# A change to a kernel

A Trainium2 kernel in raw Bass. Each change is traced through the code before it is run; then its result is given, and at the end why.

## The inputs

From the reference program:

~~~python
kernel_name = 'mk_perceiver_d1_seqx_r4_c975f2'
~~~

The reference program's inputs, by name, type and shape:

~~~text
x: float32 [1, 256, 256]
ctx_1024: float32 [1, 4096, 256]
L0_attn_w_attn: float32 [768, 256]
L0_attn_w_proj: float32 [256, 256]
L0_ffn_Wg: float32 [8, 256]
L0_ffn_W1: float32 [8, 512, 256]
L0_ffn_W2: float32 [8, 256, 512]
L0_ffn_W3: float32 [8, 512, 256]
~~~

## The kernel

This version passes the check below. Parts that the changes do not touch are left out, as marked.

~~~python
from contextlib import ExitStack
import concourse.bass as bass
import concourse.mybir as mybir
FP32 = mybir.dt.float32
FP32R = mybir.dt.float32r
BF16 = mybir.dt.bfloat16
ALU = mybir.AluOpType
ACT = mybir.ActivationFunctionType
AX = mybir.AxisListType
P = 128
T, C, S = 256, 256, 4096
TB, KC = T // P, C // P
CH = 512
NCH = S // CH
# ... lines 15 to 19 left out
E, H, CAP = 8, 512, 32
KH = H // P
EG = E // 4
EPS = 1e-5
MASKED = -1e30
TAKEN = -3e38
SLOPE8 = [2.0 ** (-0.5 * (e + 1)) for e in range(HPT)]
KBUF = 5
VC = C + 2
# ... lines 29 to 37 stand in the diff
    es = ExitStack()
    with es:
        arena_bytes = 212736
        arena = es.enter_context(nc.sbuf_tensor("arena", [P, arena_bytes // 4], FP32))
        base = nc.sbuf_base - arena_bytes
        place_at = [base]
        def at(name, shape, dtype, offset):
            return nc.alloc_sbuf_tensor_at(name, shape, dtype, offset=offset)
        def region(size):
# ... lines 47 to 62 left out
        def sem(name):
            return es.enter_context(nc.semaphore(name))
        x_sb = sb("x_sb", [P, TB, C])
        xn = sb("xn", [P, TB, C])
        xnT = sb("xnT", [P, KC, T])
        q_hi = sb("q_hi", [P, KC, T], FP32R)
        q_lo = sb("q_lo", [P, KC, T], FP32R)
# ... lines 70 to 77 left out
        q_scale = sb("q_scale", [P, 2])
# ... lines 79 to 85 left out
        rel = sb("rel", [P, 2, 2 * P])
# ... lines 87 to 90 left out
        tilemax = sb("tilemax", [P, TB, NCH])
# ... lines 92 to 94 left out
        nmax = sb("nmax", [P, NU0 + NU1, 4])
# ... lines 96 to 104 left out
        work = sb("work", [E, T])
        top = sb("top", [E, CAP])
        negtop = sb("negtop", [E, 1])
        expd = sb("expd", [E, T])
# ... lines 109 to 112 left out
        k_raw = [at(f"k_raw{j}", [P, KC, CH], FP32, k_region + 8192 * j) for j in range(KBUF)]
        k_lo = [at(f"k_lo{j}", [P, KC, CH], FP32R, k_region + 8192 * j) for j in range(KBUF)]
        k_hi = [at(f"k_hi{j}", [P, KC, CH], FP32R, k_region + 8192 * j + 4096) for j in range(KBUF)]
        wdn_sb = at("wdn_sb", [P, E, KH, C], FP32, k_region)
        after_keys = [k_region + E * KH * C * 4]
        y_T = inside(after_keys, "y_T", [P, NO, T])
        r_T = inside(after_keys, "r_T", [P, NO, T])
        qM = inside(after_keys, "qM", [P, 2, 2, T])
        v_region = region(NCH * NT * (C + VC) * 4)
        v_raw = at("v_raw", [P, NCH, NT, C], FP32, v_region)
        v_lo = at("v_lo", [P, NCH, NT, C], FP32R, v_region)
        v_hi = at("v_hi", [P, NCH, NT, VC], FP32R, v_region + NCH * NT * C * 4)
        wup_sb = at("wup_sb", [P, E, 2, KC, H], FP32, v_region)
        s_region = [region(NCH * CH * 4) for _ in range(TB)]
        sS = [at(f"sS{b}", [P, NCH, CH], FP32, s_region[b]) for b in range(TB)]
        after_s0 = [s_region[0]]
        aprobsT = inside(after_s0, "aprobsT", [P, 2, 4, 3, P])
        k_plain = inside(after_s0, "k_plain", [P, 2, T])
# ... lines 131 to 134 left out
        xg_T = inside(after_s1, "xg_T", [P, KC, E * CAP])
        act = inside(after_s1, "act", [P, EG, H])
        h_T = inside(after_s1, "h_T", [P, EG, KH, P])
        y_e = inside(after_s1, "y_e", [P, EG, C])
        xn_hi, xn_lo = (q[:, :, :].rearrange("p k t -> p (k t)").rearrange("p (b c) -> p b c", b=TB)
                        for q in (q_hi, q_lo))
        onehot = p_hi[:, 0].rearrange("p n q -> p (n q)").rearrange("p (b n) -> p b n", b=TB)
        banks = [es.enter_context(nc.psum_tensor(f"bank{i}", [P, 512], FP32)) for i in range(8)]
        s_bank, t_bank, o_bank = banks[0:4], banks[4:6], banks[6:8]
# ... lines 144 to 151 stand in the diff
        y_bank = [[banks[1], banks[2]], [banks[2], banks[3]]]
# ... lines 153 to 159 stand in the diff
        work_ps, place_ps, weight_ps = (banks[i][:, 0:TB * E] for i in (1, 4, 5))
        xg_ps = [banks[3][:, 0:E * CAP], banks[2][:, 0:E * CAP]]
        scatter_ps = banks[0][:, :].rearrange("p (g b t) -> p g b t", g=EG, b=TB)
        up_ps = [[banks[4], banks[5]], [banks[6], banks[7]]]
        hT_ps = [banks[1], banks[0]]
        down_ps = [banks[2][:, 0:C], [banks[3][:, 0:P], banks[2][:, 0:P]]]
        moe_ps = [[banks[4 + 2 * h + b][:, 0:P] for b in range(TB)] for h in range(2)]
        x_loaded = sem("x_loaded")
        k_first_loaded = [sem(f"k_first{k}_loaded") for k in range(KC)]
        k_loaded = [sem(f"k{i}_loaded") for i in range(1, NCH)]
        v_loaded = [sem(f"v{i}_loaded") for i in range(NCH)]
# ... lines 171 to 181 left out
        rel_ready = sem("rel_ready")
        rel16_ready = sem("rel16_ready")
# ... lines 184 to 195 left out
        k_hi_ready = sem("k_hi_ready")
        k_lo_halves = sem("k_lo_halves")
        k_lo_ready = sem("k_lo_ready")
# ... lines 199 to 205 left out
        p_hi_ready = sem("p_hi_ready")
        p_lo_ready = sem("p_lo_ready")
        values_done = sem("values_done")
        xn1_ready = sem("xn1_ready")
        xn1T_in_psum = sem("xn1T_in_psum")
        xn1T_ready = sem("xn1T_ready")
        k_in_psum = sem("k_in_psum")
        q_in_psum = sem("q_in_psum")
        v_in_psum = sem("v_in_psum")
# ... lines 215 to 220 stand in the diff
        aprobs_ready = sem("aprobs_ready")
        aprobsT_in_psum = sem("aprobsT_in_psum")
        aprobsT0_ready = sem("aprobsT0_ready")
        aprobsT1_dve = sem("aprobsT1_dve")
        aprobsT1_act = sem("aprobsT1_act")
        last_head0_in_psum = sem("last_head0_in_psum")
        last_head1_in_psum = sem("last_head1_in_psum")
        last_head0_ready = sem("last_head0_ready")
        last_head1_ready = sem("last_head1_ready")
# ... lines 230 to 232 left out
        y_T_ready = [sem(f"y_T{b}_ready") for b in range(TB)]
        proj_ready = sem("proj_ready")
        projected = sem("projected")
        x2_ready = sem("x2_ready")
        wg_mean_in_psum = sem("wg_mean_in_psum")
        wg_ready = sem("wg_ready")
        x2T_in_psum = sem("x2T_in_psum")
# ... lines 240 to 275 left out
        def unit_no(b, n):
            return n + NU0 * b
# ... lines 278 to 284 left out
        def last_unit_to(s):
            heads, _ = heads_of(1, NU1 - 1)
            g, j = heads[s] // 4, heads[s] % 4
            return aprobsT[:, g % 2, j, 1:3], at_bank[1][1 - s][:, 0:2 * P].rearrange("p (m q) -> p m q", m=2)
        def copies_before(n):
            by_act = sum(m in ACT_COPIES for m in range(n + 1))
            return n + 1 - by_act, by_act
        block = es.enter_context(nc.Block())
        @block.sync
        def _(sync):
            def load_k(i):
                sync.dma_start(k_raw[i % KBUF][:, :, :], ctx_t[i]).then_inc(k_loaded[i - 1], 16)
            def load_v(i):
                sync.dma_start(v_raw[:, i], ctx_v[i]).then_inc(v_loaded[i], 16)
            sync.dma_start(x_sb[:, :, :], x).then_inc(x_loaded, 16)
            for k in range(KC):
                sync.dma_start(k_raw[0][:, k], ctx_t[0, :, k]).then_inc(k_first_loaded[k], 16)
# ... lines 302 to 305 left out
            for i in range(KBUF, NCH):
# ... lines 307 to 309 left out
            for i in range(NCH - 2, NCH):
# ... lines 311 to 316 left out
            sync.wait_ge(values_done, TB * NCH)
# ... lines 318 to 325 left out
        def _(pool):
# ... lines 327 to 332 left out
            nc.gpsimd.iota(rel[:, 0], pattern=[[1, 2 * P]], base=-P, channel_multiplier=-1,
# ... lines 334 to 338 left out
            nc.gpsimd.affine_select(out=rel[:, 0], in_=rel[:, 0], compare_op=ALU.is_ge, fill=MASKED, base=P,
                                    pattern=[[-1, 2 * P]], channel_multiplier=1).then_inc(rel_ready, 1)
# ... lines 341 to 343 left out
            nc.gpsimd.memset(centre[:, :], -1.0 / C).then_inc(centre_ready, 1)
            nc.gpsimd.iota(slot_no[:, :], pattern=[[2, CAP]], base=1, channel_multiplier=0,
                           allow_small_or_imprecise_dtypes=True).then_inc(consts_ready, 1)
            pool.wait_ge(const_step, 3)
            nc.gpsimd.affine_select(out=headscale[:, :], in_=headscale[:, :], compare_op=ALU.is_ge, fill=0.0,
                                    base=HD - 1, pattern=[[HD, HPT]],
                                    channel_multiplier=-1).then_inc(consts_ready, 1)
            def rstd_of(n, b):
# ... lines 352 to 359 stand in the diff
                pool.wait_ge(v_hi_ready, i + 1)
                nc.gpsimd.tensor_tensor(v_lo[:, i], v_raw[:, i], v_hi[:, i, :, 0:C].bitcast(FP32),
                                        ALU.subtract).then_inc(v_lo_ready, 1)
# ... lines 363 to 369 stand in the diff
            nc.gpsimd.memset(vpad[:, :, :], 0.0).then_inc(vzero_ready, 1)
            for b in range(TB):
                rstd_of(1, b)
            nc.gpsimd.memset(two[:, :], 2.0).then_inc(ahead_step, 1)
            pool.wait_ge(ahead_step, 1)
            nc.gpsimd.affine_select(out=ahead[:, :], in_=two[:, :], compare_op=ALU.is_ge, fill=0.0, base=-1,
                                    pattern=[[1, P]], channel_multiplier=-1).then_inc(ahead_step, 1)
            pool.wait_ge(ahead_step, 2)
            nc.gpsimd.affine_select(out=ahead[:, :], in_=ahead[:, :], compare_op=ALU.not_equal, fill=1.0, base=0,
# ... lines 379 to 384 stand in the diff
            pool.wait_ge(xn_hi_ready, 1)
            nc.gpsimd.tensor_tensor(xn_lo, xn[:, :, :], xn_hi.bitcast(FP32), ALU.subtract).then_inc(xn_lo_ready, 1)
            pool.wait_ge(pw_ready, 1)
            for b in range(TB):
                pool.wait_ge(onehot_ready, b + 1)
                nc.gpsimd.tensor_tensor(weighted[:, b].rearrange("p (e j) -> p e j", j=CAP),
                                        onehot[:, b].rearrange("p (e j) -> p e j", j=CAP).bitcast(FP32),
                                        pw[:, b * E:(b + 1) * E].unsqueeze(2).to_broadcast([P, E, CAP]),
                                        ALU.mult).then_inc(weighted_ready, 1)
        @block.vector
        def _(dve):
# ... lines 396 to 400 left out
            def mean_of(b):
                step(nc.vector.bn_stats(stats[:, b], x_sb[:, b]))
# ... lines 403 to 406 left out
            def norm_apply(n, b, ready):
                dve.wait_ge(rstd_ready, TB * n + b + 1)
                nc.vector.tensor_scalar(xn[:, b], x_sb[:, b], meanvar[:, b, 0:1], rstd[:, b:b + 1], ALU.subtract,
                                        ALU.mult).then_inc(ready, 1)
            dve.wait_ge(x_loaded, 16)
            for b in range(TB):
                mean_of(b)
                nc.vector.tensor_scalar(xn[:, b], x_sb[:, b], meanvar[:, b, 0:1], None,
                                        ALU.subtract).then_inc(xc_ready, 1)
            for b in range(TB):
                variance_of(b)
            def split_k_half(i, k):
                dve.wait_ge(k_hi_ready, KC * i + k + 1)
                nc.vector.tensor_tensor(k_lo[i][:, k], k_raw[i][:, k], k_hi[i][:, k].bitcast(FP32),
                                        ALU.subtract).then_inc(k_lo_halves, 1)
            def queries_lo(b):
                dve.wait_ge(q_hi_ready, b + 1)
                cols = slice(b * P, (b + 1) * P)
                nc.vector.tensor_tensor(q_lo[:, :, cols], ln0_ps[b], q_hi[:, :, cols].bitcast(FP32),
                                        ALU.subtract).then_inc(q_lo_ready, 1)
            split_k_half(0, 0)
            queries_lo(0)
            split_k_half(0, 1)
            queries_lo(1)
            def keep_scores(n):
                i, b = TILES[n]
                dve.wait_ge(scores_in_psum, n + 1)
                nc.vector.tensor_scalar(sS[b][:, i], s_bank[n % 4][:, :], 1.0, None, ALU.mult, ALU.max,
                                        accum_out=tilemax[:, b, i:i + 1]).then_inc(scores_kept, 1)
            def shift_of(b):
                dve.wait_ge(scores_kept, LAST_TILE[b] + 1)
                step(nc.vector.tensor_reduce(rowmax[:, b:b + 1], tilemax[:, b], AX.X, ALU.max))
                nc.vector.tensor_scalar(shift[:, b:b + 1], rowmax[:, b:b + 1], rstd[:, b:b + 1], -1.0,
                                        ALU.mult, ALU.mult).then_inc(shift_ready, 1)
            def lo_of(n):
                dve.wait_ge(p_hi_ready, n + 1)
                nc.vector.tensor_tensor(p_lo[:, n % 2].rearrange("p n q -> p (n q)"), t_bank[n % 2][:, :],
                                        p_hi[:, n % 2].rearrange("p n q -> p (n q)").bitcast(FP32),
                                        ALU.subtract).then_inc(p_lo_ready, 1)
            keep_scores(0)
            split_k_half(1, 0)
            split_k_half(1, 1)
# ... lines 449 to 457 left out
            step(nc.vector.tensor_reduce(q_scale[:, :], headscale[:, :].rearrange("p (r u) -> p u r", u=2), AX.X,
# ... lines 459 to 461 left out
            def add_attention(b):
                dve.wait_ge(values_done, NCH * (b + 1))
                step(nc.vector.reciprocal(rdenom[:, b:b + 1], o_bank[b][:, C:C + 1]))
                step(nc.vector.scalar_tensor_tensor(x_sb[:, b], o_bank[b][:, 0:C], rdenom[:, b:b + 1], x_sb[:, b],
                                                    ALU.mult, ALU.add))
                mean_of(b)
                variance_of(b)
            def odd_queries():
                dve.wait_ge(q_in_psum, 1)
                nc.vector.tensor_scalar(qM[:, :, 1, 0:P], q_ps, q_scale[:, 1:2], None,
                                        ALU.mult).then_inc(q_odd_ready, 1)
# ... lines 473 to 482 stand in the diff
                dve.wait_ge(ascores_ready[b], 1 if b == 0 or n < 4 else 2)
                if e >= 3:
                    dve.wait_ge(aprobs_ready, e - 2)
                for s, h in enumerate(heads):
                    m, r, u = h // HPT, h % HPT // 2, h % 2
                    col = (2 * m + u) * P if b == 0 else u * 2 * P
                    last = nc.vector.tensor_tensor_reduce(
                        out=biased[:, e % 3, s * keys:(s + 1) * keys], in0=as_bank[b][r][:, col:col + keys],
                        in1=rel[:, m, 2 * P - keys:], scale=-SLOPE8[h % HPT], scalar=-MASKED, op0=ALU.add,
                        op1=ALU.min, accum_out=nmax[:, e, s:s + 1])
                last.then_inc(biased_ready, 1)
            def copy_transposed(b, n, ready):
                dve.wait_ge(aprobsT_in_psum, unit_no(b, n) + 1)
                g = heads_of(b, n)[0][0] // 4
                if g >= 2:
                    dve.wait_ge(y_in_psum[b], g - 1)
                nc.vector.tensor_copy(*transposed_to(b, n)).then_inc(ready, 1)
            def spread_sums(o, b):
                dve.wait_ge(aprobs_ready, 2 * o + 2 if b == 0 else NU0 + 4 * o + 4)
                step(nc.vector.reciprocal(rsum[:, o, b], asum[:, o, b].rearrange("p j u -> p (j u)")))
                nc.vector.tensor_copy(rwide[:, o, b], rsum[:, o, b].unsqueeze(2).to_broadcast(
                    [P, HPT, HD])).then_inc(rwide_ready[b], 1)
# ... lines 505 to 507 left out
            def normalize_y(o, b):
                cols = slice(b * P, (b + 1) * P)
                dve.wait_ge(y_in_psum[b], 2 * o + 2)
                nc.vector.tensor_tensor(y_T[:, o, cols], y_ps[b][o], r_T[:, o, cols], ALU.mult).then_inc(
                    y_T_ready[b], 1)
            def add_projected(b):
                dve.wait_ge(proj_ready, b + 1)
                nc.vector.tensor_tensor(x_sb[:, b], proj_ps[b], x_sb[:, b], ALU.add).then_inc(x2_ready, 1)
            def norm_of_projected(b):
                dve.wait_ge(x2_ready, b + 1)
                mean_of(b)
                variance_of(b)
            def scale_logits(b):
                dve.wait_ge(logits_in_psum, b + 1)
                dve.wait_ge(rstd_ready, 2 * TB + b + 1)
                nc.vector.tensor_scalar(logits[:, b], logits_ps[b], rstd[:, b:b + 1], None, ALU.mult).then_inc(
# ... lines 524 to 531 left out
            dve.wait_ge(rel16_ready, 1)
            bias_unit(0, 0)
            lo_of(13)
            bias_unit(0, 1)
            lo_of(14)
            bias_unit(0, 2)
            lo_of(15)
            bias_unit(0, 3)
            copy_transposed(0, 0, aprobsT0_ready)
            add_attention(1)
            copy_transposed(0, 1, aprobsT0_ready)
            norm_apply(1, 1, xn1_ready)
            dve.wait_ge(wg_mean_in_psum, 1)
            nc.vector.tensor_tensor(wg_centred[:, :, :], wg_mean_ps.unsqueeze(1).to_broadcast([P, KC, E]),
# ... lines 546 to 583 stand in the diff
                scale_logits(b)
            dve.wait_ge(router_in_psum, TB)
            for r in range(CAP // 8):
                best = top[:, 8 * r:8 * r + 8]
                left = router_ps if r == 0 else work[:, :]
                nc.vector.max(best, left).then_inc(best_ready, 1)
                dve.wait_ge(best_ready, r + 1)
                nc.vector.match_replace(out=work[:, :], in_to_replace=best, in_values=left,
                                        imm_value=TAKEN).then_inc(round_ready, 1)
# ... lines 593 to 598 left out
            for b in range(TB):
                dve.wait_ge(place_in_psum, 1)
                nc.vector.tensor_tensor(onehot[:, b].rearrange("p (e j) -> p e j", j=CAP),
                                        place_ps[:, b * E:(b + 1) * E].unsqueeze(2).to_broadcast([P, E, CAP]),
                                        slot_no[:, :].unsqueeze(1).to_broadcast([P, E, CAP]),
# ... lines 604 to 606 left out
            for g in range(EG):
                dve.wait_ge(silu_ready, g + 1)
                dve.wait_ge(up_in_psum, g + 1)
                nc.vector.tensor_tensor(act[:, g], up_ps[g][1][:, :], act[:, g], ALU.mult).then_inc(act_ready, 1)
            dve.wait_ge(down_in_psum, 1)
            nc.vector.tensor_copy(y_e[:, 0], down_ps[0]).then_inc(y_e_ready, 1)
            for h in range(2):
# ... lines 614 to 616 left out
                for b in range(TB):
                    dve.wait_ge(moe_in_psum, TB * h + b + 1)
                    nc.vector.tensor_tensor(x_out[:, b, cols], moe_ps[h][b], x_sb[:, b, cols], ALU.add).then_inc(
                        x_final, 1)
        @block.scalar
        def _(scalar):
            def split_k(i):
                scalar.wait_ge(k_loaded[i - 1], 16)
                nc.scalar.activation(k_hi[i % KBUF][:, :, :], k_raw[i % KBUF][:, :, :], ACT.Copy).then_inc(k_hi_ready, 1)
            def split_v(i):
                scalar.wait_ge(v_loaded[i], 16)
                nc.scalar.activation(v_hi[:, i, :, 0:C], v_raw[:, i], ACT.Copy).then_inc(v_hi_ready, 1)
            def first_half(k):
                scalar.wait_ge(k_first_loaded[k], 16)
                nc.scalar.activation(k_hi[0][:, k], k_raw[0][:, k], ACT.Copy).then_inc(k_hi_ready, 1)
            def queries_hi(b):
                scalar.wait_ge(qT_in_psum, b + 1)
                nc.scalar.activation(q_hi[:, :, b * P:(b + 1) * P], ln0_ps[b], ACT.Copy).then_inc(q_hi_ready, 1)
            first_half(0)
# ... lines 636 to 652 stand in the diff
                nc.scalar.activation(sS[b][:, i], sS[b][:, i], ACT.Exp, bias=shift[:, b:b + 1],
                                     scale=rstd[:, b:b + 1]).then_inc(probs_ready[b], 1)
            def hi_of(n):
                scalar.wait_ge(probsT_in_psum, n + 1)
                if n >= 2:
                    scalar.wait_ge(values_done, n - 1)
                nc.scalar.activation(p_hi[:, n % 2].rearrange("p n q -> p (n q)"), t_bank[n % 2][:, :],
                                     ACT.Copy).then_inc(p_hi_ready, 1)
            exps(0, 0)
            exps(1, 0)
            for n in range(8):
                hi_of(n)
                if n + 2 < NCH:
                    exps(n + 2, 0)
                if n in (2, 4):
                    exps(n // 2 - 1, 1)
                if n >= 6:
                    exps(2 * n - 10, 1)
                    exps(2 * n - 9, 1)
            def norm1_T(b):
                scalar.wait_ge(xn1T_in_psum, b + 1)
                nc.scalar.activation(xnT[:, :, b * P:(b + 1) * P], ln1_ps[b], ACT.Copy).then_inc(xn1T_ready, 1)
            def even_queries_and_keys():
                scalar.wait_ge(q_odd_ready, 1)
# ... lines 677 to 688 stand in the diff
                    scalar.wait_ge(vzero_ready, 1)
                nc.scalar.activation(v_slots[b], v_ps[b].rearrange("p (u m d) -> p u m d", u=2, d=HD),
                                     ACT.Copy).then_inc(vpad_ready, 1)
            def exp_heads(b, n, first, end):
                heads, keys = heads_of(b, n)
                e = unit_no(b, n)
                if first == 0:
                    scalar.wait_ge(biased_ready, e + 1)
                    if e >= 3:
                        scalar.wait_ge(aprobsT_in_psum, e - 2)
                for s in range(first, end):
                    g, j = heads[s] // 4, heads[s] % 4
                    last = nc.scalar.activation(aprobs[:, e % 3, s * keys:(s + 1) * keys],
                                                biased[:, e % 3, s * keys:(s + 1) * keys], ACT.Exp,
                                                bias=nmax[:, e, s:s + 1], scale=-1.0,
# ... lines 704 to 706 left out
            def copy_transposed(n):
                scalar.wait_ge(aprobsT_in_psum, unit_no(1, n) + 1)
                g = n // 2
                if g >= 2:
                    scalar.wait_ge(y_in_psum[1], g - 1)
                to, source = transposed_to(1, n)
                nc.scalar.activation(to, source, ACT.Copy).then_inc(aprobsT1_act, 1)
# ... lines 714 to 721 left out
            hi_of(12)
            copy_v(0)
            hi_of(13)
            exp_heads(0, 0, 0, 3)
            hi_of(14)
            exp_heads(0, 0, 3, 4)
            exp_heads(0, 1, 0, 2)
            hi_of(15)
            exp_heads(0, 1, 2, 4)
# ... lines 731 to 747 stand in the diff
            scalar.wait_ge(xn2_ready, TB)
            nc.scalar.activation(xn_hi, xn[:, :, :], ACT.Copy).then_inc(xn_hi_ready, 1)
            scalar.wait_ge(best_ready, 1)
            nc.scalar.activation(negtop[:, :], top[:, 0:1], ACT.Copy, scale=-1.0).then_inc(negtop_ready, 1)
            scalar.wait_ge(negtop_ready, 1)
            scalar.wait_ge(round_ready, 1)
            nc.scalar.activation(expd[:, :], router_ps, ACT.Exp, bias=negtop[:, :]).then_inc(expd_ready, 1)
            scalar.wait_ge(best_ready, CAP // 8)
            nc.scalar.activation(exptop[:, :], top[:, :], ACT.Exp, bias=negtop[:, :],
# ... lines 757 to 759 left out
            nc.scalar.activation(expd[:, :], expd[:, :], ACT.Copy, scale=wsum[:, 1:2]).then_inc(weight_ready, 1)
            scalar.wait_ge(weight_in_psum, 1)
            nc.scalar.activation(pw[:, :], weight_ps, ACT.Copy).then_inc(pw_ready, 1)
            scalar.wait_ge(xg_in_psum, 1)
            nc.scalar.activation(xg_T[:, 0], xg_ps[0], ACT.Copy).then_inc(xg0_ready, 1)
# ... lines 765 to 767 left out
            def copy_hidden(g):
                scalar.wait_ge(hT_in_psum, g + 1)
                nc.scalar.activation(h_T[:, g].rearrange("p k n -> p (k n)"), hT_ps[g][:, :],
                                     ACT.Copy).then_inc(hT_ready, 1)
            scalar.wait_ge(scatter_in_psum, 1)
            nc.scalar.activation(scatter[:, :, :, :], scatter_ps, ACT.Copy).then_inc(scatter_ready, 1)
# ... lines 774 to 780 left out
        def _(pe):
# ... lines 782 to 784 left out
            def rows_T(ps, b, done, rows=xn):
                for k in range(KC):
                    last = nc.tensor.transpose(ps[b][:, k], rows[:, b, k * P:(k + 1) * P], ident[:, :])
                last.then_inc(done, 1)
            pe.wait_ge(ident_ready, 1)
            keep_warm(banks[7], WARM_BEFORE_NORM_0)
            for b in range(TB):
                pe.wait_ge(xc_ready, b + 1)
                rows_T(ln0_ps, b, qT_in_psum)
            def score_tile(n):
                i, b = TILES[n]
# ... lines 796 to 813 stand in the diff
                cols, bank = slice(b * P, (b + 1) * P), s_bank[b][:, :]
                pe.wait_ge(q_hi_ready, b + 1)
                for k in range(KC):
                    if b == 0:
                        pe.wait_ge(k_hi_ready, k + 1)
                    nc.tensor.matmul(bank, q_hi[:, k, cols], k_hi[0][:, k], start=(k == 0), stop=False)
                if b == 0:
                    pe.wait_ge(k_lo_halves, 1)
                nc.tensor.matmul(bank, q_hi[:, 0, cols], k_lo[0][:, 0], start=False, stop=False)
                pe.wait_ge(q_lo_ready, b + 1)
                for k in range(KC):
                    nc.tensor.matmul(bank, q_lo[:, k, cols], k_hi[0][:, k], start=False, stop=False)
                if b == 0:
                    pe.wait_ge(k_lo_halves, 2)
                nc.tensor.matmul(bank, q_hi[:, 1, cols], k_lo[0][:, 1], start=False, stop=True).then_inc(
                    scores_in_psum, 1)
            def transpose_of(n):
                i, b = n % NCH, n // NCH
# ... lines 832 to 838 left out
            def values_of(n):
                i, b = n % NCH, n // NCH
# ... lines 841 to 845 left out
                for m in range(NT):
# ... lines 847 to 850 left out
                    last = nc.tensor.matmul(o_bank[b][:, 0:VC], p_lo[:, n % 2, m], v_hi[:, i, m], start=False,
                                            stop=(i == NCH - 1 and m == NT - 1))
# ... lines 853 to 859 left out
            for n in range(1, NCH + 2):
# ... lines 861 to 871 left out
            def project_queries_and_keys_1(m):
                pe.wait_ge(xn1T_ready, 2)
                for k in range(KC):
                    last = nc.tensor.matmul(q1_ps[m], wqkv_sb[:, k, m * P:(m + 1) * P], xnT[:, k, P:T],
                                            start=(k == 0), stop=(k == KC - 1))
                if m == 0:
                    last.then_inc(q_in_psum, 1)
                for k in range(KC):
                    col = C + m * P
                    last = nc.tensor.matmul(k1_ps[m], wqkv_sb[:, k, col:col + P], xnT[:, k, P:T],
                                            start=(k == 0), stop=(k == KC - 1))
                last.then_inc(k_in_psum, 1)
            def project_values(b):
                for k in range(KC):
# ... lines 886 to 895 stand in the diff
                return nc.tensor.matmul(as_bank[b][r][:, col:col + keys], qM[rows, m, u, b * P:(b + 1) * P],
                                        k_plain[rows, m, 0:keys], start=True, stop=True)
            def transpose_unit(b, n):
                e = unit_no(b, n)
                pe.wait_ge(aprobs_ready, e + 1)
                if n >= 2:
                    if b == 0:
                        pe.wait_ge(aprobsT0_ready, n - 1)
                    elif n - 2 in ACT_COPIES:
                        pe.wait_ge(aprobsT1_act, copies_before(n - 2)[1])
                    else:
                        pe.wait_ge(aprobsT1_dve, copies_before(n - 2)[0])
                for m in range(4):
                    last = nc.tensor.transpose(at_bank[b][n % 2][:, m * P:(m + 1) * P],
                                               aprobs[:, e % 3, m * P:(m + 1) * P], ident[:, :])
                last.then_inc(aprobsT_in_psum, 1)
            def values_group(g, b):
                o, u = g // 2, g % 2
                if g == 0:
                    pe.wait_ge(vpad_ready, b + 1)
                if b == 0:
                    pe.wait_ge(aprobsT0_ready, g + 1)
                else:
                    by_dve, by_act = copies_before(2 * g + 1)
                    pe.wait_ge(aprobsT1_dve, by_dve)
                    if by_act:
                        pe.wait_ge(aprobsT1_act, by_act)
# ... lines 923 to 933 left out
            def project(o, b):
                pe.wait_ge(y_T_ready[b], o + 1)
                last = nc.tensor.matmul(proj_ps[b], y_T[:, o, b * P:(b + 1) * P], wproj_sb[:, o],
                                        start=(o == 0), stop=(o == NO - 1))
                if o == NO - 1:
                    last.then_inc(proj_ready, 1)
            transpose_of(10)
            values_of(9)
            pe.wait_ge(xn1_ready, 1)
            rows_T(ln1_ps, 0, xn1T_in_psum)
            transpose_of(11)
            values_of(10)
            pe.wait_ge(wqkv_loaded, 16)
            project_queries_and_keys()
# ... lines 948 to 954 stand in the diff
                    for r in range(4):
                        last = head_scores(0, m, u, r)
            last.then_inc(ascores_ready[0], 1)
            transpose_of(13)
            values_of(12)
            transpose_of(14)
            values_of(13)
            transpose_of(15)
# ... lines 963 to 965 left out
            pe.wait_ge(biased_ready, NU0)
# ... lines 967 to 970 left out
            pe.wait_ge(vpad_ready, 1)
            for k in range(KC):
                last = nc.tensor.matmul(wg_mean_ps, centre[:, :], wg_sb[:, k], start=(k == 0), stop=(k == KC - 1))
            last.then_inc(wg_mean_in_psum, 1)
            transpose_unit(0, 2)
            values_group(1, 0)
            pe.wait_ge(xn1_ready, 2)
            rows_T(ln1_ps, 1, xn1T_in_psum)
            sums_T(0, 0)
# ... lines 980 to 1017 stand in the diff
                    bank = at_bank[1][1 - s]
                    last = nc.tensor.transpose(bank[:, m * P:(m + 1) * P],
                                               aprobs[:, (NU0 + NU1 - 1) % 3, (2 * s + m) * P:(2 * s + m + 1) * P],
                                               ident[:, :])
                last.then_inc(done, 1)
            def values_of_heads(js):
                for k in range(TB):
                    for j in js:
                        col = UW + HD + 32 * (4 + j) - HD
                        last = nc.tensor.matmul(y_ps[1][1][32 * j:32 * j + 32, :], vpad[:, k, col:col + 32],
# ... lines 1028 to 1045 stand in the diff
                pe.wait_ge(wg_ready, 1)
                for k in range(KC):
                    last = nc.tensor.matmul(logits_ps[b], xnT[:, k, b * P:(b + 1) * P], wg_centred[:, k],
                                            start=(k == 0), stop=(k == KC - 1))
                last.then_inc(logits_in_psum, 1)
            def logits_T(b):
                pe.wait_ge(logits_ready, b + 1)
                nc.tensor.transpose(router_ps[:, b * P:(b + 1) * P], logits[:, b], ident[:, :]).then_inc(
                    router_in_psum, 1)
            router_logits(0)
            pe.wait_ge(x2_ready, 2)
            rows_T(ln2_ps, 1, x2T_in_psum, rows=x_sb)
# ... lines 1058 to 1060 left out
            for r in range(CAP // 8):
                keep_warm(banks[6], WARM_PER_ROUND)
# ... lines 1063 to 1144 left out
def kernel(x, ctx_1024, L0_attn_w_attn, L0_attn_w_proj, L0_ffn_Wg, L0_ffn_W1, L0_ffn_W2, L0_ffn_W3):
# ... lines 1146 to 1148 left out
    def rows(a, n):
        return a.reshape(n, P, -1).transpose(1, 0, 2)
    ctx = np.asarray(ctx_1024)[0]
    w_qkv = np.asarray(L0_attn_w_attn).T
    w_v = w_qkv[:, 2 * C:].reshape(C, NO, 2, 4, HD).transpose(0, 2, 1, 3, 4).reshape(C, C)
    w_proj = np.asarray(L0_attn_w_proj).T.reshape(NO, 2, 4, HD, C).transpose(2, 1, 3, 0, 4).reshape(P, NO, C)
    up = [np.asarray(w).transpose(2, 0, 1).reshape(KC, P, E, H).transpose(1, 2, 0, 3)
          for w in (L0_ffn_W1, L0_ffn_W3)]
    arrays = {
        "x_in": rows(np.asarray(x)[0], TB),
        "ctx_t": ctx.reshape(NCH, CH, KC, P).transpose(0, 3, 2, 1),
        "ctx_v": ctx.reshape(NCH, NT, P, C).transpose(0, 2, 1, 3),
        "w_qkv": rows(np.concatenate([w_qkv[:, :2 * C], w_v], axis=1), KC),
        "w_proj": w_proj,
        "w_gate": rows(np.asarray(L0_ffn_Wg).T, KC),
# ... lines 1164 to 1173 left out
    return r.results[0]["x_out_dram"].transpose(1, 0, 2).reshape(1, T, C)
~~~

## The check

Each version is built for the chip and then run in the instruction-level simulator with its race detector on. The run must end, and the outputs must be finite and agree with the reference within bounds. A version can fail by a data race, a semaphore race, a deadlock, NaN or inf, wrong values, a read of memory that it has not written, or a refusal by the build. The simulator fills memory that was never written with NaN and refuses most reads of bytes that still belong to an earlier tile.

## Change 1, to the kernel above

~~~diff
--- before.py
+++ after.py
@@ -29,9 +29,9 @@
 TILES = [(i, b) for i in range(NCH - 3) for b in range(TB)] + [(i, b) for b in range(TB) for i in range(NCH - 3, NCH)]
 LAST_TILE = [max(n for n, (_, b) in enumerate(TILES) if b == block) for block in range(TB)]
 WARM_BEFORE_NORM_0 = 7
-WARM_PER_ROUND = 3
+WARM_PER_ROUND = 2
 NU0, NU1 = NG, 2 * NG
-ACT_COPIES = (1, 3, 5)
+ACT_COPIES = (1, 3, 6)
 def heads_of(b, n):
     return (range(4 * n, 4 * n + 4), P) if b == 0 else (range(2 * n, 2 * n + 2), 2 * P)
 def build(nc, x, ctx_t, ctx_v, w_qkv, w_proj, w_gate, w_up, w_down, out):
@@ -144,8 +144,8 @@
         halves = [bank[:, 0:C].rearrange("p (k t) -> p k t", k=KC) for bank in banks]
         ln0_ps, ln1_ps, ln2_ps = [halves[2], halves[3]], [halves[0], halves[4]], [halves[5], halves[3]]
         k_ps, q_ps = halves[1], halves[2]
-        q1_ps = [banks[7][:, 0:P], banks[3][:, 0:P]]
-        k1_ps = [banks[5][:, 0:P], banks[3][:, P:2 * P]]
+        q1_ps = [banks[7][:, 0:P], banks[0][:, 0:P]]
+        k1_ps = [banks[5][:, 0:P], banks[0][:, P:2 * P]]
         v_ps = [banks[3][:, 0:C], banks[3][:, C:2 * C]]
         as_bank = [banks[0:4], banks[4:8]]
         at_bank = [[banks[6], banks[0]], [banks[0], banks[1]]]
@@ -153,7 +153,7 @@
         y_ps = [[bank[:, 0:P] for bank in pair] for pair in y_bank]
         r_ps = [[bank[:, P:2 * P] for bank in pair] for pair in y_bank]
         r_ps[1][1] = banks[6][:, 0:P]
-        proj_ps = [banks[3][:, 0:C], banks[4][:, 0:C]]
+        proj_ps = [banks[4][:, 0:C], banks[4][:, 0:C]]
         wg_mean_ps = banks[3][:, C:C + E]
         logits_ps = [banks[5][:, C:C + E], banks[3][:, C:C + E]]
         router_ps = banks[0][0:E, 0:T]
@@ -215,6 +215,7 @@
         k_plain_ready = sem("k_plain_ready")
         q_even_ready = sem("q_even_ready")
         q_odd_ready = sem("q_odd_ready")
+        q1_ready = sem("q1_ready")
         vpad_ready = sem("vpad_ready")
         ascores_ready = [sem(f"ascores{b}_ready") for b in range(TB)]
         biased_ready = sem("biased_ready")
@@ -352,8 +353,12 @@
                 pool.wait_ge(vareps_ready, TB * n + b + 1)
                 nc.gpsimd.tensor_tensor(rstd[:, b:b + 1], vareps[:, b:b + 1], power[:, :],
                                         ALU.pow).then_inc(rstd_ready, 1)
+            def split_k_half(i, k):
+                pool.wait_ge(k_hi_ready, KC * i + k + 1)
+                nc.gpsimd.tensor_tensor(k_lo[i][:, k], k_raw[i][:, k], k_hi[i][:, k].bitcast(FP32),
+                                        ALU.subtract).then_inc(k_lo_ready, 1)
             def split_k(i):
-                pool.wait_ge(k_hi_ready, i + 3)
+                pool.wait_ge(k_hi_ready, i + KC + 2)
                 nc.gpsimd.tensor_tensor(k_lo[i % KBUF][:, :, :], k_raw[i % KBUF][:, :, :],
                                         k_hi[i % KBUF][:, :, :].bitcast(FP32), ALU.subtract).then_inc(k_lo_ready, 1)
             def split_v(i):
@@ -363,7 +368,9 @@
             pool.wait_ge(power_ready, 1)
             for b in range(TB):
                 rstd_of(0, b)
-            for i in range(2, NCH):
+            for k in range(KC):
+                split_k_half(2, k)
+            for i in range(3, NCH):
                 split_k(i)
             for i in range(NCH):
                 split_v(i)
@@ -379,6 +386,7 @@
                                     pattern=[[-1, P]], channel_multiplier=1).then_inc(ahead_ready, 1)
             for b in range(TB):
                 rstd_of(2, b)
+            for b in range(TB):
                 pool.wait_ge(rstd_ready, 2 * TB + b + 1)
                 nc.gpsimd.tensor_scalar(xn[:, b], x_sb[:, b], meanvar[:, b, 0:1], rstd[:, b:b + 1], ALU.subtract,
                                         ALU.mult).then_inc(xn2_ready, 1)
@@ -473,10 +481,11 @@
             def keys_1():
                 dve.wait_ge(k_in_psum, 2)
                 nc.vector.tensor_copy(k_plain[:, 0, P:T], k1_ps[0]).then_inc(k_plain_ready, 1)
-            def odd_queries_1(m):
+            def queries_1(m):
                 dve.wait_ge(q_in_psum if m == 0 else k_in_psum, m + 2)
-                nc.vector.tensor_scalar(qM[:, m, 1, P:T], q1_ps[m], q_scale[:, 1:2], None,
-                                        ALU.mult).then_inc(q_odd_ready, 1)
+                nc.vector.tensor_tensor(qM[:, m, :, P:T], q1_ps[m].unsqueeze(1).to_broadcast([P, 2, P]),
+                                        q_scale[:, :].unsqueeze(2).to_broadcast([P, 2, P]), ALU.mult).then_inc(
+                                            q1_ready, 1)
             def bias_unit(b, n):
                 heads, keys = heads_of(b, n)
                 e = unit_no(b, n)
@@ -546,38 +555,37 @@
                                     wg_sb[:, :, :], ALU.add).then_inc(wg_ready, 1)
             spread_sums(0, 0)
             copy_transposed(0, 2, aprobsT0_ready)
-            odd_queries_1(0)
+            queries_1(0)
             keys_1()
             copy_transposed(0, 3, aprobsT0_ready)
             spread_sums(1, 0)
-            def bias_and_copy(biased_unit, copied_unit):
-                bias_unit(1, biased_unit)
-                copy_transposed(1, copied_unit, aprobsT1_dve)
             bias_unit(1, 0)
-            odd_queries_1(1)
             bias_unit(1, 1)
+            queries_1(1)
+            bias_unit(1, 2)
+            bias_unit(1, 3)
             take_sums(0, 0)
             normalize_y(0, 0)
-            bias_and_copy(2, 0)
-            bias_unit(1, 3)
+            copy_transposed(1, 0, aprobsT1_dve)
+            bias_unit(1, 4)
             take_sums(1, 0)
             normalize_y(1, 0)
             copy_transposed(1, 2, aprobsT1_dve)
-            bias_unit(1, 4)
             bias_unit(1, 5)
             spread_sums(0, 1)
-            bias_and_copy(6, 4)
+            bias_unit(1, 6)
             bias_unit(1, 7)
+            copy_transposed(1, 4, aprobsT1_dve)
+            copy_transposed(1, 5, aprobsT1_dve)
             add_projected(0)
+            spread_sums(1, 1)
+            dve.wait_ge(last_head0_in_psum, 1)
+            nc.vector.tensor_copy(*last_unit_to(0)).then_inc(last_head0_ready, 1)
             take_sums(0, 1)
             normalize_y(0, 1)
-            copy_transposed(1, 6, aprobsT1_dve)
-            spread_sums(1, 1)
-            dve.wait_ge(last_head1_in_psum, 1)
-            nc.vector.tensor_copy(*last_unit_to(1)).then_inc(last_head1_ready, 1)
             take_sums(1, 1)
+            normalize_y(1, 1)
             norm_of_projected(0)
-            normalize_y(1, 1)
             add_projected(1)
             norm_of_projected(1)
             for b in range(TB):
@@ -636,17 +644,17 @@
             queries_hi(0)
             first_half(1)
             queries_hi(1)
-            scalar.wait_ge(k_loaded[0], 16)
-            for k in range(KC):
-                nc.scalar.activation(k_hi[1][:, k], k_raw[1][:, k], ACT.Copy).then_inc(k_hi_ready, 1)
-            split_k(2)
-            scalar.wait_ge(rel_ready, 1)
-            nc.scalar.activation(rel[:, 1], rel[:, 0], ACT.Copy, scale=1.0 / 16).then_inc(rel16_ready, 1)
+            for i in (1, 2):
+                scalar.wait_ge(k_loaded[i - 1], 16)
+                for k in range(KC):
+                    nc.scalar.activation(k_hi[i][:, k], k_raw[i][:, k], ACT.Copy).then_inc(k_hi_ready, 1)
             for i in range(3, NCH):
                 split_k(i)
                 split_v(i - 3)
             for i in range(NCH - 3, NCH):
                 split_v(i)
+            scalar.wait_ge(rel_ready, 1)
+            nc.scalar.activation(rel[:, 1], rel[:, 0], ACT.Copy, scale=1.0 / 16).then_inc(rel16_ready, 1)
             def exps(i, b):
                 if i == 0:
                     scalar.wait_ge(shift_ready, b + 1)
@@ -677,12 +685,9 @@
                 nc.scalar.activation(qM[:, :, 0, 0:P], q_ps, ACT.Copy, scale=q_scale[:, 0:1]).then_inc(q_even_ready, 1)
                 scalar.wait_ge(k_in_psum, 1)
                 nc.scalar.activation(k_plain[:, :, 0:P], k_ps, ACT.Copy).then_inc(k_plain_ready, 1)
-            def even_queries_and_keys_1(m):
-                scalar.wait_ge(q_odd_ready, m + 2)
-                nc.scalar.activation(qM[:, m, 0, P:T], q1_ps[m], ACT.Copy, scale=q_scale[:, 0:1]).then_inc(
-                    q_even_ready, 1)
-                if m == 1:
-                    nc.scalar.activation(k_plain[:, 1, P:T], k1_ps[1], ACT.Copy).then_inc(k_plain_ready, 1)
+            def keys_1():
+                scalar.wait_ge(q1_ready, 2)
+                nc.scalar.activation(k_plain[:, 1, P:T], k1_ps[1], ACT.Copy).then_inc(k_plain_ready, 1)
             def copy_v(b):
                 scalar.wait_ge(v_in_psum, b + 1)
                 if b == 0:
@@ -731,17 +736,18 @@
             exp_heads(0, 2, 0, 4)
             exp_heads(0, 3, 0, 4)
             norm1_T(1)
-            even_queries_and_keys_1(0)
             for n in range(NU1):
                 exp_heads(1, n, 0, 2)
                 if n == 0:
-                    even_queries_and_keys_1(1)
-                if n >= 1 and n - 1 in ACT_COPIES:
-                    copy_transposed(n - 1)
+                    keys_1()
                 if n == 3:
+                    copy_transposed(1)
+                if n == 4:
+                    copy_transposed(3)
                     copy_v(1)
-            scalar.wait_ge(last_head0_in_psum, 1)
-            nc.scalar.activation(*last_unit_to(0), ACT.Copy).then_inc(last_head0_ready, 1)
+            copy_transposed(6)
+            scalar.wait_ge(last_head1_in_psum, 1)
+            nc.scalar.activation(*last_unit_to(1), ACT.Copy).then_inc(last_head1_ready, 1)
             for b in range(TB):
                 scalar.wait_ge(x2T_in_psum, b + 1)
                 nc.scalar.activation(xnT[:, :, b * P:(b + 1) * P], ln2_ps[b], ACT.Copy).then_inc(x2T_ready, 1)
@@ -796,18 +802,20 @@
                 j, cols, bank = i % KBUF, slice(b * P, (b + 1) * P), s_bank[n % 4][:, :]
                 if n >= 4:
                     pe.wait_ge(scores_kept, n - 3)
-                pe.wait_ge(k_hi_ready, KC * i + 1 if i < 2 else i + 3)
+                pe.wait_ge(k_hi_ready, KC * i + 1 if i < 3 else i + KC + 2)
                 nc.tensor.matmul(bank, q_hi[:, 0, cols], k_hi[j][:, 0], start=True, stop=False)
                 nc.tensor.matmul(bank, q_lo[:, 0, cols], k_hi[j][:, 0], start=False, stop=False)
-                if i == 1:
+                if i < 3:
                     pe.wait_ge(k_hi_ready, KC * i + 2)
                 nc.tensor.matmul(bank, q_hi[:, 1, cols], k_hi[j][:, 1], start=False, stop=False)
                 nc.tensor.matmul(bank, q_lo[:, 1, cols], k_hi[j][:, 1], start=False, stop=False)
-                if i > 1:
-                    pe.wait_ge(k_lo_ready, i - 1)
+                if i > 2:
+                    pe.wait_ge(k_lo_ready, i + KC - 2)
                 for k in range(KC):
                     if i == 1:
                         pe.wait_ge(k_lo_halves, KC * i + k + 1)
+                    if i == 2:
+                        pe.wait_ge(k_lo_ready, k + 1)
                     last = nc.tensor.matmul(bank, q_hi[:, k, cols], k_lo[j][:, k], start=False, stop=(k == KC - 1))
                 last.then_inc(scores_in_psum, 1)
             def first_tile(b):
@@ -886,10 +894,13 @@
                     last = nc.tensor.matmul(v_ps[b], xnT[:, k, b * P:(b + 1) * P], wqkv_sb[:, k, 2 * C:3 * C],
                                             start=(k == 0), stop=(k == KC - 1))
                 last.then_inc(v_in_psum, 1)
-            def queries_ready(n):
-                pe.wait_ge(k_plain_ready, n)
-                pe.wait_ge(q_even_ready, n)
-                pe.wait_ge(q_odd_ready, n)
+            def queries_ready():
+                pe.wait_ge(k_plain_ready, 1)
+                pe.wait_ge(q_even_ready, 1)
+                pe.wait_ge(q_odd_ready, 1)
+            def queries_1_ready(m):
+                pe.wait_ge(k_plain_ready, m + 2)
+                pe.wait_ge(q1_ready, m + 1)
             def head_scores(b, m, u, r):
                 rows, keys = slice(32 * r, 32 * r + 32), P * (b + 1)
                 col = (2 * m + u) * P if b == 0 else u * 2 * P
@@ -948,7 +959,7 @@
             project_values(0)
             transpose_of(12)
             values_of(11)
-            queries_ready(1)
+            queries_ready()
             pe.wait_ge(vpad_ready, 1)
             for m in range(2):
                 for u in range(2):
@@ -980,38 +991,38 @@
             transpose_unit(0, 3)
             project_queries_and_keys_1(0)
             values_group(2, 0)
-            queries_ready(2)
+            queries_1_ready(0)
             for u in range(2):
                 for r in range(4):
                     last = head_scores(1, 0, u, r)
             last.then_inc(ascores_ready[1], 1)
+            pe.wait_ge(aprobsT0_ready, NU0)
             project_queries_and_keys_1(1)
             values_group(3, 0)
             sums_T(1, 0)
-            pe.wait_ge(aprobsT0_ready, NU0)
+            project_values(1)
+            queries_1_ready(1)
             transpose_unit(1, 0)
-            pe.wait_ge(y_T_ready[0], 1)
-            transpose_unit(1, 1)
-            project_values(1)
-            transpose_unit(1, 2)
-            queries_ready(3)
             pe.wait_ge(biased_ready, unit_no(1, 3) + 1)
             for u in range(2):
                 for r in range(4):
                     last = head_scores(1, 1, u, r)
             last.then_inc(ascores_ready[1], 1)
+            pe.wait_ge(y_T_ready[0], 1)
+            transpose_unit(1, 1)
+            transpose_unit(1, 2)
             transpose_unit(1, 3)
-            pe.wait_ge(vpad_ready, 2)
-            transpose_unit(1, 4)
             pe.wait_ge(wproj_loaded, 16)
+            pe.wait_ge(biased_ready, unit_no(1, 4) + 1)
             for o in range(NO):
                 project(o, 0)
+            transpose_unit(1, 4)
+            pe.wait_ge(vpad_ready, 2)
             values_group(0, 1)
-            transpose_unit(1, 5)
             values_group(1, 1)
             sums_T(0, 1)
+            transpose_unit(1, 5)
             transpose_unit(1, 6)
-            pe.wait_ge(x2_ready, 1)
             values_group(2, 1)
             def last_head_T(s, done):
                 for m in range(2):
@@ -1028,18 +1039,19 @@
                                                 aprobsT[:, 1, j, 1 + k], start=False, stop=(k == 1))
                 return last
             pe.wait_ge(aprobs_ready, NU0 + NU1)
-            pe.wait_ge(aprobsT1_act, copies_before(5)[1])
+            pe.wait_ge(aprobsT1_dve, copies_before(5)[0])
             last_head_T(0, last_head0_in_psum)
-            pe.wait_ge(aprobsT1_dve, copies_before(6)[0])
+            pe.wait_ge(aprobsT1_act, copies_before(6)[1])
             last_head_T(1, last_head1_in_psum)
             pe.wait_ge(biased_ready, NU0 + NU1)
-            project(0, 1)
             sums_T(1, 1)
             values_of_heads(range(2))
+            pe.wait_ge(x2_ready, 1)
+            rows_T(ln2_ps, 0, x2T_in_psum, rows=x_sb)
             pe.wait_ge(last_head0_ready, 1)
             pe.wait_ge(last_head1_ready, 1)
             values_of_heads(range(2, 4)).then_inc(y_in_psum[1], 1)
-            rows_T(ln2_ps, 0, x2T_in_psum, rows=x_sb)
+            project(0, 1)
             project(1, 1)
             def router_logits(b):
                 pe.wait_ge(x2T_ready, b + 1)
~~~

### Trace

1. Hunks in order.
- `WARM_PER_ROUND` 3 to 2; `ACT_COPIES` (1,3,5) to (1,3,6).
- `q1_ps[1]`, `k1_ps[1]` move from bank 3 to bank 0; `proj_ps[0]` moves from bank 3 to bank 4, sharing columns with `proj_ps[1]`.
- New semaphore `q1_ready`.
- Pool: `split_k_half(2, k)`, new `k_hi_ready` counts, chunk 2 halved; `rstd_of(2, b)` split from the `xn` writes.
- DVE: `queries_1(m)` writes both halves of `qM[:, m, :, P:T]`; reordered `bias_unit`, copies, sums; last head 0 moves to DVE.
- ACT: chunk 2 halved, `rel16` later, `keys_1` only, copies 1, 3, 6, last head 1.
- PE: new `score_tile` waits, `queries_1_ready`, reordered second-block attention and projection.

2. Key counts. `k_hi_ready`: chunks 0, 1, 2 give two each, so 6 after chunk 2, 7 after chunk 3, 11 after chunk 7; `i + KC + 2` is 7 and 11. For chunk 2, `KC * i + 1` = 5, then 6. `k_lo_ready` on Pool: 1 and 2 for the halves, 3 for chunk 3, 7 for chunk 7; `i + KC - 2` is 3 and 7. Does in-place `k_lo[2][:, 0]` overwrite `k_raw` that ACT still reads? Pool waits for 5, posted by the ACT half that read it, and ACT's next half is disjoint. Lines 307 to 309, which reload buffers, are left out.

3. `rel16` later on ACT: DVE's `dve.wait_ge(rel16_ready, 1)` stands before `bias_unit(0, 0)`, and `rel_ready` comes from Pool without any need of ACT. Closed.

4. Is `queries_1` legal? Output [P,2,P] in SBUF; `in0` is a PSUM view with a step-0 dimension, `in1` is `q_scale` [P,2] widened. That is one PSUM tensor input, within the PSUM page of the Trainium skill, which allows VectorE at most one. Column u of `q_scale` lands in `qM[:, m, u]`, which is what `head_scores` reads. `q_scale` is written earlier on DVE through `step(`.

5. `k_plain_ready` has two later producers: DVE `keys_1` and ACT `keys_1`. Can the wait for 2 be met by the ACT one? ACT waits `q1_ready, 2`, posted by `queries_1(1)`, which follows DVE `keys_1` on VectorE's FIFO; moreover `queries_1(1)` needs `k_in_psum` 3, which PE posts only after `queries_1_ready(0)` has passed the wait for 2. The order is fixed.

6. Bank 0 under `project_queries_and_keys_1(1)`. Earlier users: block 0 scores, read before `biased_ready` 4, which PE waits for; transposes of units (0,1) and (0,3), read by DVE before `aprobsT0_ready` 4. The new `pe.wait_ge(aprobsT0_ready, NU0)` stands ahead. The next writer is `transpose_unit(1, 0)`; `queries_1_ready(1)` requires `q1_ready` 2 and `k_plain_ready` 3, covering both readers. DVE and ACT do not read bank 0 together, since ACT waits on DVE's completion. The two `start` groups in bank 0 are sequential and `first_mm` clears bits, not data.

7. Bank 3. `project_values(1)` overlaps `wg_mean_ps`; DVE reads that before copy (0,3), covered by `aprobsT0_ready` 4. `values_group(2, 1)` lost its `x2_ready` wait, but the projection no longer sits in bank 3; `v_ps[1]` is drained by `vpad_ready` 2, waited for before `values_group(0, 1)`.

8. Bank 4. `head_scores(1, 1, u, 0)` fills it; heads 8 and 9 have r = 0, so unit (1,4) alone reads it. `pe.wait_ge(biased_ready, unit_no(1, 4) + 1)` is 9, then `project(o, 0)`. `project(0, 1)` reuses the same columns: it follows `pe.wait_ge(x2_ready, 1)`, posted by `add_projected(0)` after its read. Closed.

9. First-block scores for m = 0 in banks 4 to 7: bank 7 (`q1_ps[0]`) and bank 5 (`k1_ps[0]`) are released by `q1_ready` 1 and `k_plain_ready` 2; bank 6 held transpose (0,2), copied by DVE before `queries_1(0)`; bank 4 held `ln1_ps[1]`, released by `xn1T_ready` 2.

10. Copy counts with (1,3,6): DVE does 0, 2, 4, 5; ACT 1, 3, 6. Transpose 2 waits dve 1; 3 act 1; 4 dve 2; 5 act 2; 6 dve 3. `values_group(2, 1)` waits dve 4, act 2. `last_head_T(0)` writes bank 1, last held by unit 5, and waits dve 4; `last_head_T(1)` writes bank 0, last held by unit 6, and waits act 3. Each names the true reader.

11. Can the new order deadlock? PE, with NU0 = 4:
- After `queries_1_ready(1)`, ACT `keys_1` needs only exp(1,0), which needs `biased_ready` 5 and `aprobsT_in_psum` 2.
- `biased_ready` 8 needs bias(1,3), e = 7, `aprobs_ready` 5: exp(1,0). Available.
- Transpose (1,3) needs ACT copy 1, placed after exp(1,3), which needs `aprobsT_in_psum` 5, already posted by (1,0).
- `project(1, 0)` needs `y_T_ready[0]` 2, after bias(1,4): `ascores_ready[1]` 2 and `aprobs_ready` 6, both met.
- Transpose (1,4) needs exp(1,4): `biased_ready` 9, `aprobsT_in_psum` 6. Copy (1,2) precedes bias(1,5) on DVE.
- `sums_T(0, 1)` needs `spread_sums(0, 1)`, after bias(1,5), wanting `aprobs_ready` 7, then 8.
- DVE bias(1,7) wants `aprobs_ready` 9; copy 4 wants `y_in_psum[1]` 1 from group 0, before transpose 6 on PE; copy 5 wants transpose 5, also before transpose 6.
- ACT exp(1,7) wants `aprobsT_in_psum` 9, copy 6 wants 11 and `y_in_psum[1]` 2, all ahead of `last_head_T`.
- `sums_T(1, 1)` needs `spread_sums(1, 1)`, which stands before DVE's wait on `last_head0_in_psum`. No cycle.

12. Bank 1 and bank 2 reuse: transpose (1,1) writes bank 1 after `y_T_ready[0]` 1, with `take_sums(0, 0)` ahead of it on DVE. `values_group(0, 1)` writes bank 2 after `project(1, 0)` has waited `y_T_ready[0]` 2. `aprobsT` slots: groups 2 and 3 wait `y_in_psum[1]` 1 and 2; last heads follow group 1 on PE. The increments inside `values_group` are in lines left out.

13. Tail. `rows_T(ln2_ps, 0)` in bank 5 follows `biased_ready` 12 and `x2_ready` 1. It sits between the two halves of `values_of_heads` in bank 3, and a transpose clears bits only in its own bank. `project(0, 1)` waits `y_T_ready[1]` 1. Block 1's `ln2_ps` in bank 3 follows `x2_ready` 2, after `normalize_y(1, 1)` on DVE. `keep_warm` in bank 6 follows `take_sums(1, 1)` the same way.

14. Pool's split loop: both `rstd_of(2, b)` run, then `xn` writes wait `rstd_ready` 5 and 6. `variance_of(1)` does not depend on `xn`. Values are unchanged.

15. No fault was found. The riskiest access is `project(0, 1)` into the columns `proj_ps[0]` used, closed by `pe.wait_ge(x2_ready, 1)`; next is bank 0 for `q1_ps[1]`, closed by `pe.wait_ge(aprobsT0_ready, NU0)` and `queries_1_ready(1)`. Residual doubt lies in left-out lines such as 307 to 309 and 923 to 933. The forecast is a pass.

Verdict before the run: it passes the check (chance of passing: 86 in 100).

### Result

The version passed the check. It also gave the right result on a Trainium2 chip.

## Why change 1 passed

A near version failed with a data race:

~~~text
PsumBankConflict: PSUM bank conflict (core 0): PE WRITE(bank0) and the earlier DVE READ(bank0) both use PSUM bank 0, partitions 0-31, and nothing orders them: the earlier instruction is DVE instruction #105 and engine PE is only synchronized with DVE instructions through #104.
Prior Instruction I-423 : DVE TensorCopy wait:S[y0_in_psum]>=2 out=[dt.float32@aprobsT_118_set+1536:[[3072, 128], [384, 4], [1, 128]]] in=[dt.float32@bank0_set:[[512, 128], [1, 512]]]  update:S[aprobsT0_ready]++1
[cut]
~~~

From that version to this one:

~~~diff
--- before.py
+++ after.py
@@ -997,4 +997,5 @@
                     last = head_scores(1, 0, u, r)
             last.then_inc(ascores_ready[1], 1)
+            pe.wait_ge(aprobsT0_ready, NU0)
             project_queries_and_keys_1(1)
             values_group(3, 0)
~~~

The place that could most easily break is bank 0. The change moves `q1_ps[1]` and `k1_ps[1]` there from bank 3, while `at_bank = [[banks[6], banks[0]], [banks[0], banks[1]]]` still puts the transpose of unit (0,3) in bank 0. DVE evacuates that transpose with `copy_transposed(0, 3, aprobsT0_ready)`, the fourth increment of that semaphore.

`project_queries_and_keys_1(1)` then writes bank 0 from PE. Its own printed wait is `pe.wait_ge(xn1T_ready, 2)`. `queries_1_ready(0)`, ahead of it, needs `k_plain_ready` 2 and `q1_ready` 1, and both DVE increments come before that copy in DVE order. The added `pe.wait_ge(aprobsT0_ready, NU0)`, with NU0 = 4, names the copy itself.

The near version lacks that line here. Its message names a PE write of bank 0 against a DVE TensorCopy that reads bank 0 and posts `aprobsT0_ready`, with PE synchronized only through the DVE instruction before. The TensorCopy is the copy of unit (0,3): it waits for `y0_in_psum` at 2, which is `g - 1` for g = 3. The PE write is likely the first projection matmul into `q1_ps[1]`, since the message prints no PE instruction.

The rule comes from the message; the PSUM page of the Trainium skill also has such collisions raise an error on the chip.

The trace in hindsight. The forecast was right. Step 6 decided it: it names the reads of units (0,1) and (0,3) in bank 0 and the added wait for 4 that covers them; the read of unit (0,3) is the one in the near version's message. Step 15 ranks this second, behind `project(0, 1)`, whose wait on `x2_ready` also holds.

Two slips leave the verdict untouched. Step 11 says that "ACT `keys_1` needs only exp(1,0)", but `keys_1` also has `scalar.wait_ge(q1_ready, 2)`, so it needs DVE's `queries_1(1)` and, ahead of that, bias(1,1); step 5 names this wait, and it closes no cycle. Step 9 says "First-block scores", but `head_scores(1, 0, u, r)` in banks 4 to 7 belongs to block 1, the second block.

Steps 2, 4, 11 and 12 lean on left-out lines; the pass settles those doubts.

To carry over. When a PSUM tile moves to another bank, list that bank's last readers and check that the new writer is synchronized with each engine through the last reader itself, for example by a semaphore count that it posts, not only through an earlier instruction of the same engine.
